# A change to a kernel

A Trainium2 kernel in raw Bass. Each change is traced through the code before it is run; then its result is given, and at the end why.

## The inputs

The reference program's inputs, by name, type and shape:

~~~text
L0_attn_a_x: float32 [16, 512, 128]
L0_attn_a_Wqkv: float32 [384, 128]
L0_attn_a_bqkv: float32 [384]
L0_attn_a_Wo: float32 [128, 128]
L0_attn_a_bo: float32 [128]
L0_attn_a_wq: float32 [8]
L0_attn_a_wk: float32 [8]
L0_attn_b_w_qkv: float32 [384, 128]
L0_attn_b_b_qkv: float32 [384]
L0_attn_b_w1_write: float32 [64, 128]
L0_attn_b_w2_write: float32 [64, 128]
L0_attn_b_w1_read: float32 [64, 128]
L0_attn_b_w2_read: float32 [64, 128]
L0_attn_b_w_out: float32 [128, 128]
L0_attn_b_b_out: float32 [128]
L0_attn_b_decay_logits: float32 [16]
L0_attn_b_bias_scale: float32 [16]
L0_ffn_router_w: float32 [8, 128]
L0_ffn_router_b: float32 [8]
L0_ffn_temperature: float32 [1]
L0_ffn_wg: float32 [8, 128, 256]
L0_ffn_wp: float32 [8, 128, 256]
L0_ffn_wo: float32 [8, 256, 128]
L1_attn_a_W_qkv: float32 [128, 384]
L1_attn_a_W_out: float32 [128, 128]
L1_attn_a_rel_emb: float32 [32, 16]
L1_attn_b_Wq: float32 [1024, 128]
L1_attn_b_Wk: float32 [1024, 128]
L1_attn_b_Wv: float32 [1024, 128]
L1_attn_b_Wo: float32 [128, 1024]
L1_attn_b_bo: float32 [128]
L1_attn_b_q_scale: float32 [16, 1, 64]
L1_attn_b_k_scale: float32 [16, 1, 64]
L1_ffn_Ws: float32 [128, 8]
L1_ffn_bs: float32 [8]
L1_ffn_W1: float32 [8, 128, 512]
L1_ffn_b1: float32 [8, 512]
L1_ffn_W2: float32 [8, 512, 128]
L1_ffn_b2: float32 [8, 128]
~~~

## The kernel

This version passes the check below. Parts that the changes do not touch are left out, as marked.

~~~python
from contextlib import ExitStack
import numpy as np
import concourse.bass as bass
from concourse import mybir
from concourse.alu_op_type import AluOpType as ALU
ACT = mybir.ActivationFunctionType
F32 = mybir.dt.float32
BF16 = mybir.dt.bfloat16
I32 = mybir.dt.int32
AX_X = mybir.AxisListType.X
AX_XY = mybir.AxisListType.XY
RMAX = bass.bass_isa.ReduceOp.max
P = 128
D = 128
S = 512
TPB = S // P
H = 16
DH = D // H
ALL_PAIRS = (3, 3, 3)
LARGE_PAIRS = (3, 2, 1)
G = 4
# ... lines 22 to 28 left out
def layout_constants():
# ... lines 30 to 39 left out
    b = np.searchsorted(BUCKET_STARTS, np.abs(rel), side="right") + 16 * (rel > 0)
    oh = np.zeros((P, 512))
    oh[b, np.arange(512)] = 1.0
    c["bucket"] = oh
    far = np.zeros((P, 8))
# ... lines 45 to 50 left out
    part = np.zeros((P, 3))
    for j in range(3):
        part[4 * j:4 * j + 4, j] = 1.0
    c["part"] = part
    own = np.zeros((P, 512))
    for j in range(3):
        for kb in range(TPB):
            own[4 * j + kb, kb * P:(kb + 1) * P] = 1.0
    c["own"] = own
    e = p % 8
    c["same_expert"] = (e[:, None] == e[None, :])
    c["earlier"] = (e[:, None] == e[None, :]) & ((p // 8)[:, None] < (p // 8)[None, :])
    t, b = np.arange(TPB)[:, None], np.arange(16)[None, :]
    c["tile"] = np.tile((TPB * b + t).reshape(1, -1), (P, 1))
# ... lines 65 to 70 stand in the diff
for _n, _v in layout_constants().items():
    CONST_AT[_n] = (_at, _v.shape[1])
    _at += _v.shape[1]
CONST_COLS = _at
def pack_constants():
    return np.concatenate([v.astype(np.float32) for v in layout_constants().values()], axis=1)
def const(A, name):
    o, n = CONST_AT[name]
    return A["consts"][:, o:o + n]
class Semaphores:
    def __init__(self, nc, ctx):
        self.nc, self.ctx, self.by_name = nc, ctx, {}
    def __call__(self, name):
        if name not in self.by_name:
            self.by_name[name] = self.ctx.enter_context(self.nc.semaphore(name))
        return self.by_name[name]
    def fresh(self, name):
        return self.ctx.enter_context(self.nc.semaphore(name))
    def clear(self):
        with self.nc.Block() as block:
            @block.sync
            def _(sp):
                for s in self.by_name.values():
                    sp.sem_clear(s)
class Chain:
    def __init__(self, eng, sem):
        self.eng, self.sem, self.n = eng, sem, 0
    def restart(self):
        self.eng.sem_clear(self.sem)
        self.n = 0
    def __call__(self, instruction):
        self.n += 1
        instruction.then_inc(self.sem, 1)
        self.eng.wait_ge(self.sem, self.n)
# ... lines 105 to 108 left out
    link(nc.vector.scalar_tensor_tensor(out=t, in0=y, scalar=-0.5, in1=y, op0=ALU.mult, op1=ALU.mult))
    link(nc.vector.tensor_tensor(t, t, v, ALU.mult))
    link(nc.vector.scalar_tensor_tensor(out=y, in0=t, scalar=1.5, in1=y, op0=ALU.add, op1=ALU.mult))
def rsqrt(nc, link, y, v, t):
    rsqrt_guess(nc, link, y, v)
    for _ in range(4):
# ... lines 115 to 118 left out
def statistics(nc, link, x, st, tiles):
    for t in range(tiles):
        last = nc.vector.bn_stats(st[:, t, 0:6], x[:, t, :])
    link(last)
    for t in range(tiles):
        last = nc.vector.bn_aggr(st[:, t, 6:8], st[:, t, 0:6])
    link(last)
    link(nc.vector.tensor_scalar(st[:, :, 8], st[:, :, 7], 1e-5, None, ALU.add))
    rsqrt(nc, link, st[:, :, 9], st[:, :, 8], st[:, :, 10])
def normalise(nc, xn, x, st):
    for t in range(TPB):
        last = nc.vector.tensor_scalar(xn[:, t, :], x[:, t, :], st[:, t, 6:7], st[:, t, 9:10],
                                       ALU.subtract, ALU.mult)
    return last
def rows(ap):
    return ap.partition_broadcast(P)
def narrow_attention(nc, sem, A, X, kind, NB, w, safe=SAFE):
    rms, decay, relative = kind == "rms", kind == "decay", kind == "relative"
    natural = relative
    ctx = ExitStack()
    with ctx:
        def sb(name, shape, dt=F32):
            return ctx.enter_context(nc.sbuf_tensor(f"{name}_{kind}", shape, dt))
        def ps(name, shape):
            return ctx.enter_context(nc.psum_tensor(f"{name}_{kind}", shape, F32))
# ... lines 144 to 152 left out
        T = NB * TPB
        ident = sb("ident", [P, P])
# ... lines 155 to 158 left out
        stats = sb("stats", [P, T, 12])
# ... lines 160 to 162 left out
        xn = sq[:, 0:TPB * D].rearrange("p (t d) -> p t d", d=D) if decay else sb("xn", [P, TPB, D])
# ... lines 164 to 177 left out
        flag = sb("flag", [1, 1], I32)
        R = H * TPB
# ... lines 180 to 218 left out
            ends = sb("ends", [12, 2, H])
# ... lines 220 to 228 left out
        bench = ps("bench", [P, S])
        scr = nc.dram_tensor(f"scratch_{kind}", (PARTS, 3 * DH, H, S), BF16, kind="Internal").ap()
        by_part = [scr[i].rearrange("(d j) h t -> j d h t", j=3) if i % 2 else
                   scr[i].rearrange("(j d) h t -> j d h t", j=3) for i in range(PARTS)]
        if relative:
            bias_rows = nc.dram_tensor("bias_rows", (H, 512), F32, kind="Internal").ap()
        no_shift = nc.dram_tensor(f"no_shift_{kind}", (3, H, S), BF16, kind="Internal").ap()
        shifts = nc.dram_tensor(f"shifts_{kind}", (3, H * TPB, P), BF16, kind="Internal").ap()
        loaded, setup_pe, setup_act, setup_dve = sem("loaded"), sem("setup_pe"), sem("setup_act"), sem("setup_dve")
# ... lines 238 to 241 left out
        stats_ready, xn_ready, xT_filled, xT_ready = sem("stats_ready"), sem("xn_ready"), sem("xT_filled"), sem("xT_ready")
# ... lines 243 to 254 left out
        sums_ready, pool_seen = sem("sums_ready"), sem("pool_seen")
# ... lines 256 to 259 left out
        zT_ready, y_filled, x_updated, dve_step = sem("zT_ready"), sem("y_filled"), sem("x_updated"), sem("dve_step")
# ... lines 261 to 268 left out
        loads = [(ident[:], const(A, "ident"))]
# ... lines 270 to 459 left out
        block = nc.Block()
# ... lines 461 to 1201 left out
def feed_forward(nc, sem, A, X, kind, NB, w, uid):
    top2 = kind == "top2"
    E = 8
    T = NB * TPB
    PE_ROWS = NB * E
    KEEP = NB * S // E
    FC = 2 if top2 else 4
    ctx = ExitStack()
    with ctx:
        def sb(name, shape, dt=F32):
            return ctx.enter_context(nc.sbuf_tensor(f"{name}_{uid}", shape, dt))
        def ps(name, shape):
            return ctx.enter_context(nc.psum_tensor(f"{name}_{uid}", shape, F32))
        ident = sb("ident", [P, P])
        xnT = sb("xnT", [P, NB * S]) if top2 else None
        xn = sb("xn", [P, 2, TPB, D])
        xt = sb("xt", [P, S])
        stats = sb("stats", [P, T, 12])
        gate = sb("gate", [P, TPB, NB, E])
        gate2 = sb("gate2", [PE_ROWS, S])
        work = sb("work", [P, TPB, NB, E])
        work2 = sb("work2", [PE_ROWS, S])
        pick = sb("pick", [P, TPB, NB, E])
        tok = sb("tok", [P, 4, T])
        col = sb("col", [P, 8])
        colT = sb("colT", [P, 4], I32)
        rb = sb("rb", [P, E])
        rw = sb("rw", [P, E])
        temp = sb("temp", [P, 1])
        rank = sb("rank", [P, E])
        if top2:
            rw_raw = sb("rw_raw", [E, D])
            up = sb("up", [P, 2, E, FC * P])
            relu = sb("relu", [P, 2, S])
        else:
            JT = KEEP // P
            up = sb("up", [P, 2, FC * P])
            down = sb("down", [P, 2, FC, D])
# ... lines 1240 to 1243 left out
            ones = sb("ones", [PE_ROWS, S])
            same = sb("same", [P, P])
            earlier = sb("earlier", [P, P])
            tile = sb("tile", [P, T])
            index = sb("index", [P, 16])
            count = sb("count", [P, P])
            place = sb("place", [P, T, E], I32)
            cut = sb("cut", [P, T, E], I32)
# ... lines 1252 to 1263 left out
            xg = sb("xg", [P, 2, JT, D])
            xgT = sb("xgT", [P, 2, KEEP])
            hid = sb("hid", [P, 2, FC, KEEP])
            yg = sb("yg", [P, 2, JT, D])
            xn_rows = nc.dram_tensor(f"xn_rows_{uid}", (NB * S, D), F32, kind="Internal").ap()
            x_rows = nc.dram_tensor(f"x_rows_{uid}", (NB * S, D), F32, kind="Internal").ap()
        if top2:
            down = sb("down", [P, E, FC, D])
            hid = sb("hid", [P, 2, FC, S])
        hbank = ps("hbank", [P, 2, 2, S])
        ybank = ps("ybank", [P, 2, S])
        bench = ps("bench", [P, S])
        small = ps("small", [P, S])
        loaded, setup_pe, setup_done = sem("loaded"), sem("setup_pe"), sem("setup_done")
        xn_ready, xT_filled, xT_ready = sem("xn_ready"), sem("xT_filled"), sem("xT_ready")
        sc_filled, sc_drained, dve_step = sem("sc_filled"), sem("sc_drained"), sem("dve_step")
        v_out, a_out, p_out = sem("v_out"), sem("a_out"), sem("p_out")
        up_filled, relu_ready, hid_ready = sem("up_filled"), sem("relu_ready"), sem("hid_ready")
        y_filled, y_added = sem("y_filled"), sem("y_added")
        counted, summed, big_loaded = sem("counted"), sem("summed"), sem("big_loaded")
# ... lines 1284 to 1290 left out
        xg_turned, xgT_ready, yg_ready = sem("xg_turned"), sem("xgT_ready"), sem("yg_ready")
# ... lines 1292 to 1295 left out
        pool_seen, bias_ready = sem("pool_seen"), sem("bias_ready")
# ... lines 1297 to 1299 left out
        loads = [(ident[:], const(A, "ident")), (rank[:], const(A, "rank")), (rb[:], rows(A[w["rb"]]))]
# ... lines 1301 to 1312 left out
        block = nc.Block()
# ... lines 1314 to 1361 left out
            def _(act):
                with act.Fori(0, NB) as b:
                    act.wait_ge(xT_filled, b + 2)
                    act.wait_ge(sc_filled, 1 + b)
                    if top2:
                        act.wait_ge(p_out, 1 + b)
                    nc.scalar.copy(xt[:], bench[:]).then_inc(xT_ready, 1)
            if top2:
                @block.gpsimd
                def _(pool):
                    with pool.Fori(0, NB) as b:
                        pool.wait_ge(xT_ready, b + 2)
                        nc.gpsimd.tensor_copy(xnT[:, bass.ds(b * S, S)], xt[:]).then_inc(p_out, 1)
# ... lines 1375 to 1401 left out
                def take_scores(b):
                    dve.wait_ge(sc_filled, b + 2)
                    g = gate[:, :, bass.ds(b, 1), :].rearrange("p t b e -> p t (b e)")
                    nc.vector.tensor_tensor(g, small[:, 0:TPB * E].rearrange("p (t e) -> p t e", e=E),
                                            rb[:].unsqueeze(1).to_broadcast([P, TPB, E]), ALU.add).then_inc(sc_drained, 1)
# ... lines 1407 to 1415 left out
        flat = [g[:].rearrange("p t b e -> p (t b) e") for g in (gate, work, pick)]
        G1, W1, K1 = flat
        def over_e(v):
            return v.unsqueeze(2).to_broadcast([P, T, E])
        block = nc.Block()
        with block:
            @block.tensor
            def _(pe):
                def to_rows(n):
                    pe.wait_ge(v_out, n)
                    for t in range(TPB):
                        last = nc.tensor.transpose(bench[0:PE_ROWS, t * P:(t + 1) * P],
                                                   gate[:, t].rearrange("p b e -> p (b e)"), ident[:])
                    last.then_inc(p_out, 1)
                def to_tokens(n, src=gate2):
                    pe.wait_ge(v_out, n)
                    for t in range(TPB):
                        last = nc.tensor.transpose(bench[:, t * PE_ROWS:(t + 1) * PE_ROWS],
                                                   src[:, t * P:(t + 1) * P], ident[0:PE_ROWS, 0:PE_ROWS])
                    last.then_inc(p_out, 1)
# ... lines 1436 to 1485 left out
            def _(dve):
                link = Chain(dve, dve_step)
                link.restart()
                def from_rows(n, dst=gate2):
                    dve.wait_ge(p_out, base + n)
                    link(nc.vector.tensor_copy(dst[:], bench[0:PE_ROWS, :]))
                def from_tokens(n):
                    dve.wait_ge(p_out, base + n)
                    link(nc.vector.tensor_copy(gate[:].rearrange("p t b e -> p (t b e)"),
                                               bench[:, 0:TPB * PE_ROWS]))
# ... lines 1496 to 1536 left out
                else:
# ... lines 1538 to 1544 left out
                    R = slice(0, PE_ROWS)
# ... lines 1546 to 1743 left out
        block = nc.Block()
        with block:
            @block.sync
            def _(sp):
                def do(i, e, u):
                    sp.wait_ge(y_filled, i * 4 + 1)
                    sp.dma_start(up[:, u, :], w1_of[:, bass.ds(e, 1), :].rearrange("d e f -> d (e f)")
                                 ).then_inc(weights[u], 16)
                    sp.dma_start(down[:, u], w2_of[:, bass.ds(e, 1)].rearrange("f e c d -> f (e c) d")
                                 ).then_inc(weights[u], 16)
                pair(sp, do)
                sp.wait_ge(scattered, 16 * JT * E)
                sp.dma_start(X[:], x_rows.rearrange("(i p) d -> p i d", p=P)).then_inc(x_back, 16)
                sp.wait_ge(x_back, 16)
# ... lines 1758 to 1789 left out
            def _(pe):
                def do(i, e, u):
# ... lines 1792 to 1810 left out
                    for half in range(2):
# ... lines 1812 to 1821 left out
                        last.then_inc(y_filled, 1)
                pair(pe, do)
            @block.scalar
            def _(act):
                def do(i, e, u):
                    act.wait_ge(bias_ready, e + 1)
                    for half in range(2):
                        for c in range(FC):
                            act.wait_ge(up_filled, e * (2 * FC) + (half * FC + c + 1))
                            act.wait_ge(y_filled, i * 4 + 1)
                            n = half * FC + c
                            nc.scalar.activation(
                                hid[:, u, c, half * S:(half + 1) * S], hbank[:, n % 4 // 2, n % 2, :],
                                ACT.Gelu_apprx_tanh, bias=b1[:, u, c:c + 1]).then_inc(hid_ready, 1)
                pair(act, do)
            @block.vector
            def _(dve):
                def do(i, e, u):
                    dve.wait_ge(y_filled, i * 4 + 1)
                    nc.vector.tensor_copy(b1[:, u, :], b1T[:, bass.ds(e * FC, FC)]).then_inc(bias_ready, 1)
                    for half in range(2):
                        dve.wait_ge(xg_turned, e * 2 + (half + 2))
                        nc.vector.tensor_copy(xgT[:, u, half * S:(half + 1) * S], bench[:]).then_inc(xgT_ready, 1)
                    dve.wait_ge(added, e + 1)
                    for half in range(2):
                        dve.wait_ge(y_filled, e * 2 + (half + 2))
                        for j in range(HALF):
                            at = HALF * half + j
                            last = nc.vector.tensor_scalar(
                                yg[:, u, at, :], ybank[:, half, j * D:(j + 1) * D],
# ... lines 1852 to 1857 stand in the diff
    ctx = ExitStack()
    with ctx:
        def sb(name, shape, dt=F32):
            return ctx.enter_context(nc.sbuf_tensor(f"{name}_wide", shape, dt))
        def ps(name, shape):
            return ctx.enter_context(nc.psum_tensor(f"{name}_wide", shape, F32))
        ident = sb("ident", [P, P])
        wT = sb("wT", [P, 3, H * W])
# ... lines 1866 to 1869 left out
        xn = sb("xn", [P, TPB, D])
        stats = sb("stats", [P, TPB, 12])
# ... lines 1872 to 1878 left out
        ones = sb("ones", [P, W])
# ... lines 1880 to 1886 left out
        bench = ps("bench", [P, 2, S])
        loaded, setup_pe, setup_act, setup_dve = sem("loaded"), sem("setup_pe"), sem("setup_act"), sem("setup_dve")
        xn_ready, xT_filled, xT_ready = sem("xn_ready"), sem("xT_filled"), sem("xT_ready")
# ... lines 1890 to 1895 left out
        y_filled, x_updated, dve_step = sem("y_filled"), sem("x_updated"), sem("dve_step")
        raw = prob[:].rearrange("p a b c -> p (a b c)")
        QR = 3 * C * D
        loads = [(ident[:], const(A, "ident")), (bo_t[:], rows(A[w["bo"]])),
# ... lines 1900 to 1905 left out
        block = nc.Block()
        with block:
            @block.sync
            def _(sp):
                for dst, src in loads:
                    sp.dma_start(dst, src).then_inc(loaded, 16)
                sp.wait_ge(loaded, 16 * len(loads))
# ... lines 1913 to 1926 left out
            def _(act):
                flat = wT[:].rearrange("p i o -> p (i o)")
                for n in range(C):
                    act.wait_ge(setup_pe, n + 1)
                    dst = flat[:, n * S:(n + 1) * S] if n < 6 else \
                        woT[:].rearrange("p c d -> p (c d)")[:, (n - 6) * S:(n - 5) * S]
                    nc.scalar.copy(dst, bench[:, n % 2, :]).then_inc(setup_act, 1)
                act.wait_ge(setup_pe, C + 1)
                nc.scalar.copy(kw[:], obank[:, 0:C]).then_inc(setup_act, 1)
            @block.vector
            def _(dve):
                link = Chain(dve, dve_step)
                link.restart()
                dve.sem_inc(y_filled, 1)
                link(nc.vector.memset(ones[:], 1.0))
                dve.wait_ge(loaded, 16 * len(loads))
                nc.vector.scalar_tensor_tensor(out=scales[:, 0, :], in0=scales[:, 0, :], scalar=W ** -0.5,
                                               in1=scales[:, 1, :], op0=ALU.mult, op1=ALU.mult).then_inc(setup_dve, 1)
# ... lines 1945 to 2009 left out
        block = nc.Block()
        with block:
# ... lines 2012 to 2149 left out
            def _(dve):
                link = Chain(dve, dve_step)
                def do(b, step, *a):
# ... lines 2153 to 2177 left out
                    if step == "SUM":
                        Q, i = a
                        dve.wait_ge(exp_done, b * UNITS + (4 * Q + i + 2))
                        first = prob[:, Q % 2, 0, :] if i == 0 else sums[:, Q % 2, :]
# ... lines 2182 to 2186 left out
                    if step == "Z":
# ... lines 2188 to 2190 left out
                        if Q == 0 and not at_start(c, 0):
                            dve.wait_ge(y_filled, c + 1)
                        link(nc.vector.reciprocal(rinv[:], rbank[:]))
                        nc.vector.tensor_tensor(zT[:, Q, :], obank[:], rinv[:], ALU.mult).then_inc(z_ready, 1)
                        dve.wait_ge(z_ready, c * C + (Q + 1))
                    if step == "Y":
                        dve.wait_ge(y_filled, o + 2)
                        xo = X[:, bass.ds(o * TPB, TPB), :]
                        link(nc.vector.tensor_tensor(xo, xo, bo_t[:].unsqueeze(1).to_broadcast([P, TPB, D]), ALU.add))
# ... lines 2200 to 2203 left out
def model(nc, A, out, NB=16, stages=8):
    x = A["L0_attn_a_x"].rearrange("b (t p) d -> p (b t) d", p=P)
    y = out.rearrange("b (t p) d -> p (b t) d", p=P)
    with ExitStack() as ctx:
        X = ctx.enter_context(nc.sbuf_tensor("X", [P, NB * TPB, D], F32))
        sem = Semaphores(nc, ctx)
        x_loaded = ctx.enter_context(nc.semaphore("x_loaded"))
        with nc.Block() as block:
            @block.sync
            def _(sp):
                for b in range(NB):
                    sp.dma_start(X[:, b * TPB:(b + 1) * TPB, :], x[:, b * TPB:(b + 1) * TPB, :]).then_inc(x_loaded, 16)
                sp.wait_ge(x_loaded, 16 * NB)
        phases = [
# ... lines 2218 to 2231 stand in the diff
                wqkv="L1_attn_a_W_qkv", wo="L1_attn_a_W_out", emb="L1_attn_a_rel_emb")),
            lambda: feed_forward(nc, sem, A, X, "choice", NB, dict(
                rw="L1_ffn_Ws", rb="L1_ffn_bs", w1="L1_ffn_W1", b1="L1_ffn_b1", w2="L1_ffn_W2",
                b2="L1_ffn_b2"), "choice_a"),
            lambda: wide_attention(nc, sem, A, X, NB, dict(
                wq="L1_attn_b_Wq", wk="L1_attn_b_Wk", wv="L1_attn_b_Wv", wo="L1_attn_b_Wo", bo="L1_attn_b_bo",
                qs="L1_attn_b_q_scale", ks="L1_attn_b_k_scale")),
            lambda: feed_forward(nc, sem, A, X, "choice", NB, dict(
                rw="L1_ffn_Ws", rb="L1_ffn_bs", w1="L1_ffn_W1", b1="L1_ffn_b1", w2="L1_ffn_W2",
                b2="L1_ffn_b2"), "choice_b"),
        ]
        run = range(stages) if isinstance(stages, int) else stages
# ... lines 2244 to 2246 left out
        with nc.Block() as block:
            @block.sync
            def _(sp):
                for b in range(NB):
                    sp.dma_start(y[:, b * TPB:(b + 1) * TPB, :], X[:, b * TPB:(b + 1) * TPB, :]).then_inc(x_loaded, 16)
                sp.wait_ge(x_loaded, 32 * NB)
def kernel(**inputs):
# ... lines 2254 to 2262 left out
    shape = inputs["L0_attn_a_x"].shape
# ... lines 2264 to 2267 left out
~~~

## The check

Each version is built for the chip and then run in the instruction-level simulator with its race detector on. The run must end, and the outputs must be finite and agree with the reference within bounds. A version can fail by a data race, a semaphore race, a deadlock, NaN or inf, wrong values, a read of memory that it has not written, or a refusal by the build. The simulator fills memory that was never written with NaN and refuses most reads of bytes that still belong to an earlier tile.

## Change 1, to the kernel above

~~~diff
--- before.py
+++ after.py
@@ -65,6 +65,10 @@
     c["index"] = np.tile(p[:, None], (1, 16))
     c["count"] = np.tile(np.arange(P), (P, 1))
     c["rank"] = np.tile(8.0 - np.arange(8), (P, 1))
+    lower, higher = np.triu_indices(8, 1)
+    key = 16 * lower + higher
+    c["pairs"] = np.tile(np.concatenate([16 * (8 - lower) + 8 - higher, np.diff(key, prepend=0)]), (P, 1))
+    c["until"] = (p[:, None] >= p[None, :])
     return c
 CONST_AT = {}
 _at = 0
@@ -1852,6 +1856,469 @@
                                 prob[:, bass.ds(e, 1), at:at + 1].rearrange("p e x -> p (e x)"), None, ALU.mult)
                         last.then_inc(yg_ready, 1)
                 pair(dve, do)
+def pair_feed_forward(nc, sem, A, X, NB, w, uid):
+    E = 8
+    FC = 2
+    T = NB * TPB
+    ROWS = NB * E
+    NQ = E * (E - 1) // 2
+    RING = 4
+    WR = 3
+    BLOCKS = -(-((NB * S + NQ * (P - 1)) // P) // RING) * RING
+    C = D + 4
+    GATES, TOKEN = D, D + 2
+    CH = NQ // 4
+    CW = CH * T
+    GROUP = 4
+    ctx = ExitStack()
+    with ctx:
+        def sb(name, shape, dt=F32):
+            return ctx.enter_context(nc.sbuf_tensor(f"{name}_{uid}", shape, dt))
+        def ps(name, shape):
+            return ctx.enter_context(nc.psum_tensor(f"{name}_{uid}", shape, F32))
+        ident = sb("ident", [P, P])
+        xng = sb("xng", [P, T * C])
+        xn = xng[:].rearrange("p (i c) -> p i c", c=C)
+        back = xng[:, 0:T * D].rearrange("p (i d) -> p i d", d=D)
+        xt = sb("xt", [P, 2, S])
+        stats = sb("stats", [P, T, 12])
+        gate = sb("gate", [P, TPB, NB, E])
+        gate2 = sb("gate2", [ROWS, S])
+        work = sb("work", [P, TPB, NB, E])
+        work2 = sb("work2", [ROWS, S])
+        pick = sb("pick", [P, TPB, NB, E])
+        tok = sb("tok", [P, 10, T])
+        col = sb("col", [P, 8])
+        rb = sb("rb", [P, E])
+        rw = sb("rw", [P, E])
+        temp = sb("temp", [P, 1])
+        rank = sb("rank", [P, E])
+        rw_raw = sb("rw_raw", [E, D])
+        up = sb("up", [P, 2, E, FC * P])
+        down = sb("down", [P, E, FC, D])
+        tile = sb("tile", [P, T])
+        index = sb("index", [P, 16])
+        count = sb("count", [P, P])
+        pairs = sb("pairs", [P, 2, NQ])
+        until = sb("until", [P, P])
+        untilb = sb("untilb", [P, P], BF16)
+        onesb = sb("onesb", [P, P], BF16)
+        ones = sb("ones", [P, CW])
+        blank = sb("blank", [P, C])
+        member = sb("member", [P, NQ, T], BF16)
+        place = sb("place", [P, NQ, T])
+        spot = sb("spot", [P, T])
+        spots = sb("spots", [P, T], I32)
+        held = sb("held", [P, 6, NQ])
+        heldi = sb("heldi", [P, NQ], I32)
+        owner = sb("owner", [1, BLOCKS, NQ])
+        ownkey = sb("ownkey", [1, BLOCKS])
+        ownint = sb("ownint", [1, BLOCKS], I32)
+        experts = sb("experts", [1, BLOCKS, 2], I32)
+        xg = sb("xg", [P, RING, C])
+        pair_up = sb("pair_up", [P, WR, 2, 2, FC * P])
+        relu = sb("relu", [P, 2, 2 * FC * P])
+        hid = sb("hid", [P, 2, 2 * FC * P])
+        part = sb("part", [P, 2, D])
+        yg = sb("yg", [P, RING, D])
+        gbank = ps("gbank", [P, 2, S])
+        pbank = ps("pbank", [P, 2, S])
+        ybank = ps("ybank", [P, 2, S])
+        bench = ps("bench", [P, 2, S])
+        xg_rows = nc.dram_tensor(f"xg_rows_{uid}", (BLOCKS * P, C), F32, kind="Internal").ap()
+        y_rows = nc.dram_tensor(f"y_rows_{uid}", (NB * S + P, D), F32, kind="Internal").ap()
+        loaded, setup_pe, setup_done = sem("loaded"), sem("setup_pe"), sem("setup_done")
+        big_loaded, blank_ready, blanked = sem("big_loaded"), sem("blank_ready"), sem("blanked")
+        xn_ready, xT_filled, xT_ready = sem("xn_ready"), sem("xT_filled"), sem("xT_ready")
+        sc_filled, sc_drained, dve_step = sem("sc_filled"), sem("sc_drained"), sem("dve_step")
+        v_out, a_out, p_out = sem("v_out"), sem("a_out"), sem("p_out")
+        members, totals, before, spots_ready = sem("members"), sem("totals"), sem("before"), sem("spots_ready")
+        rows_placed, experts_ready, pool_seen = sem("rows_placed"), sem("experts_ready"), sem("pool_seen")
+        fetched = [sem(f"fetched{u}") for u in range(RING)]
+        y_sent = [sem(f"y_sent{u}") for u in range(RING)]
+        xg_turned, xgT_ready, up_filled, hid_ready = sem("xg_turned"), sem("xgT_ready"), sem("up_filled"), sem("hid_ready")
+        lower_up, higher_up = sem("lower_up"), sem("higher_up")
+        relu_ready = sem("relu_ready")
+        y_filled, part_ready, yg_ready, x_added = sem("y_filled"), sem("part_ready"), sem("yg_ready"), sem("x_added")
+        y_back = [sem(f"y_back{g}") for g in range(NB // GROUP)]
+        loads = [(ident[:], const(A, "ident")), (rank[:], const(A, "rank")), (rb[:], rows(A[w["rb"]])),
+                 (rw_raw[:], A[w["rw"]]), (temp[:], rows(A[w["temp"]])), (index[:], const(A, "index")),
+                 (tile[:], const(A, "tile")), (count[:], const(A, "count")),
+                 (pairs[:].rearrange("p a q -> p (a q)"), const(A, "pairs")), (until[:], const(A, "until"))]
+        big = [(up[:, 0], A[w["wg"]].rearrange("e d f -> d e f")), (up[:, 1], A[w["wp"]].rearrange("e d f -> d e f"))]
+        for e in range(E):
+            big += [(down[:, e], A[w["w2"]][e].rearrange("(c f) d -> f c d", f=P))]
+        flat = [g[:].rearrange("p t b e -> p (t b) e") for g in (gate, work, pick)]
+        G1, W1, K1 = flat
+        def over_e(v):
+            return v.unsqueeze(2).to_broadcast([P, T, E])
+        def by_row(v):
+            return v.rearrange("p (b t) -> p t b", t=TPB)
+        def by_tile(v):
+            return v.rearrange("p (t b) -> p t b", t=TPB)
+        count_banks = [ybank[:, 0, 0:CW], ybank[:, 1, 0:CW], bench[:, 0, 0:CW], bench[:, 1, 0:CW]]
+        until_banks = [gbank[:, 0, 0:CW], gbank[:, 1, 0:CW], pbank[:, 0, 0:CW], pbank[:, 1, 0:CW]]
+        block = nc.Block()
+        with block:
+            @block.sync
+            def _(sp):
+                for dst, src in loads:
+                    sp.dma_start(dst, src).then_inc(loaded, 16)
+                sp.wait_ge(blank_ready, 1)
+                sp.dma_start(xg_rows.rearrange("(k p) c -> p k c", p=P),
+                             blank[:].unsqueeze(1).to_broadcast([P, BLOCKS, C])).then_inc(blanked, 16)
+                for dst, src in big:
+                    sp.dma_start(dst, src).then_inc(big_loaded, 16)
+                def fetch(k, u):
+                    sp.dma_start(xg[:, u, :], xg_rows[bass.ds(k * P, P), :]).then_inc(fetched[u], 16)
+                sp.wait_ge(rows_placed, 16 * T)
+                for u in range(RING):
+                    fetch(u, u)
+                with sp.Fori(0, BLOCKS // RING - 1) as i:
+                    for u in range(RING):
+                        sp.wait_ge(y_sent[u], i * 16 + 16)
+                        fetch(i * RING + (RING + u), u)
+                for u in range(RING):
+                    sp.wait_ge(y_sent[u], 16 * (BLOCKS // RING))
+                in_rows = y_rows[0:NB * S].rearrange("(i p) d -> p i d", p=P)
+                for g in range(NB // GROUP):
+                    at = slice(g * GROUP * TPB, (g + 1) * GROUP * TPB)
+                    sp.dma_start(back[:, at], in_rows[:, at]).then_inc(y_back[g], 16)
+                sp.wait_ge(big_loaded, 16 * len(big))
+            @block.tensor
+            def _(pe):
+                pe.wait_ge(loaded, 16 * len(loads))
+                nc.tensor.transpose(ybank[:, 0, 0:E], rw_raw[:], ident[0:E, 0:E]).then_inc(setup_pe, 1)
+                pe.wait_ge(setup_done, 1)
+                def scores(b):
+                    pe.wait_ge(xT_ready, b + 1)
+                    if b >= 2:
+                        pe.wait_ge(sc_drained, b - 1)
+                    for t in range(TPB):
+                        last = nc.tensor.matmul(ybank[:, b % 2, t * E:(t + 1) * E], xt[:, b % 2, t * P:(t + 1) * P], rw[:],
+                                                start=True, stop=True)
+                    last.then_inc(sc_filled, 1)
+                for b in range(NB):
+                    pe.wait_ge(xn_ready, b + 1)
+                    if b >= 2:
+                        pe.wait_ge(xT_ready, b - 1)
+                    for t in range(TPB):
+                        last = nc.tensor.transpose(bench[:, b % 2, t * P:(t + 1) * P], xn[:, b * TPB + t, 0:D], ident[:])
+                    last.then_inc(xT_filled, 1)
+                    if b:
+                        scores(b - 1)
+                scores(NB - 1)
+                def to_rows(n):
+                    pe.wait_ge(v_out, n)
+                    for t in range(TPB):
+                        last = nc.tensor.transpose(bench[0:ROWS, 0, t * P:(t + 1) * P],
+                                                   gate[:, t].rearrange("p b e -> p (b e)"), ident[:])
+                    last.then_inc(p_out, 1)
+                def to_tokens(n):
+                    pe.wait_ge(v_out, n)
+                    for t in range(TPB):
+                        last = nc.tensor.transpose(bench[:, 0, t * ROWS:(t + 1) * ROWS],
+                                                   gate2[:, t * P:(t + 1) * P], ident[0:ROWS, 0:ROWS])
+                    last.then_inc(p_out, 1)
+                for i in range(3):
+                    to_rows(5 * i + 3)
+                    to_tokens(5 * i + 5)
+                pe.wait_ge(members, 1)
+                chunks = member[:].rearrange("p (c q) t -> p c (q t)", c=4)
+                for c in range(4):
+                    nc.tensor.matmul(count_banks[c], onesb[:], chunks[:, c], start=True, stop=True).then_inc(totals, 1)
+                for c in range(4):
+                    nc.tensor.matmul(until_banks[c], untilb[:], chunks[:, c], start=True, stop=True).then_inc(before, 1)
+                def turn(k):
+                    pe.wait_ge(fetched[k % RING], 16 * (k // RING + 1))
+                    if k >= 2:
+                        pe.wait_ge(xgT_ready, k - 1)
+                    nc.tensor.transpose(bench[:, k % 2, 0:P], xg[:, k % RING, 0:D], ident[:]).then_inc(xg_turned, 1)
+                def rise(k):
+                    pe.wait_ge(xgT_ready, k + 1)
+                    pe.wait_ge(lower_up, k + 1)
+                    pe.wait_ge(higher_up, k + 1)
+                    if k >= 2:
+                        pe.wait_ge(hid_ready, k - 1)
+                    for m, bank in enumerate((gbank, pbank)):
+                        for j in range(2):
+                            for c in range(FC):
+                                at = (j * FC + c) * P
+                                last = nc.tensor.matmul(
+                                    bank[:, k % 2, at:at + P], pair_up[:, k % WR, m, j, c * P:(c + 1) * P],
+                                    xt[:, k % 2, 0:P], start=True, stop=True, skip_group_check=True)
+                    last.then_inc(up_filled, 1)
+                def fall(k):
+                    pair = [pe.value_load(experts[0:1, k, j:j + 1], min_val=0, max_val=E - 1) for j in range(2)]
+                    pe.wait_ge(hid_ready, k + 1)
+                    if k >= 2:
+                        pe.wait_ge(yg_ready, k - 1)
+                    for j in range(2):
+                        for c in range(FC):
+                            at = (j * FC + c) * P
+                            last = nc.tensor.matmul(
+                                ybank[:, k % 2, j * D:(j + 1) * D], hid[:, k % 2, at:at + P],
+                                down[:, bass.ds(pair[j], 1), c, :].rearrange("p e d -> p (e d)"),
+                                start=(c == 0), stop=(c == FC - 1), skip_group_check=True)
+                    last.then_inc(y_filled, 1)
+                pe.wait_ge(spots_ready, 1)
+                pe.wait_ge(experts_ready, 1)
+                pe.wait_ge(big_loaded, 16 * len(big))
+                turn(0)
+                turn(1)
+                rise(0)
+                for k in range(1, BLOCKS):
+                    if k + 1 < BLOCKS:
+                        turn(k + 1)
+                    rise(k)
+                    fall(k - 1)
+                fall(BLOCKS - 1)
+            @block.scalar
+            def _(act):
+                for b in range(NB):
+                    act.wait_ge(xT_filled, b + 1)
+                    if b >= 2:
+                        act.wait_ge(sc_filled, b - 1)
+                    nc.scalar.copy(xt[:, b % 2, :], bench[:, b % 2, :]).then_inc(xT_ready, 1)
+                for i in range(3):
+                    act.wait_ge(v_out, 5 * i + 1)
+                    nc.scalar.activation(W1, G1, ACT.Exp).then_inc(a_out, 1)
+                    act.wait_ge(v_out, 5 * i + 2)
+                    nc.scalar.activation(tok[:, 1, :], tok[:, 1, :], ACT.Ln).then_inc(a_out, 1)
+                    act.wait_ge(v_out, 5 * i + 4)
+                    nc.scalar.activation(work2[:], gate2[:], ACT.Exp, bias=col[0:ROWS, 1:2],
+                                         accum_out=col[0:ROWS, 2:3]).then_inc(a_out, 1)
+                    act.wait_ge(a_out, 4 * i + 3)
+                    nc.scalar.activation(col[0:ROWS, 3:4], col[0:ROWS, 2:3], ACT.Ln).then_inc(a_out, 1)
+                act.wait_ge(v_out, 16)
+                nc.scalar.activation(G1, G1, ACT.Exp).then_inc(a_out, 1)
+                def copy_turned(k):
+                    act.wait_ge(xg_turned, k + 1)
+                    if k >= 2:
+                        act.wait_ge(up_filled, k - 1)
+                    nc.scalar.copy(xt[:, k % 2, 0:P], bench[:, k % 2, 0:P]).then_inc(xgT_ready, 1)
+                def rectify(k):
+                    act.wait_ge(up_filled, k + 1)
+                    if k >= 2:
+                        act.wait_ge(hid_ready, k - 1)
+                    nc.scalar.activation(relu[:, k % 2, :], gbank[:, k % 2, :], ACT.Relu).then_inc(relu_ready, 1)
+                def lower_part(k):
+                    act.wait_ge(y_filled, k + 1)
+                    if k >= 2:
+                        act.wait_ge(yg_ready, k - 1)
+                    nc.scalar.activation(part[:, k % 2, :], ybank[:, k % 2, 0:D], ACT.Copy,
+                                         scale=xg[:, k % RING, GATES:GATES + 1]).then_inc(part_ready, 1)
+                def bring_lower(k):
+                    e = act.value_load(experts[0:1, k, 0:1], min_val=0, max_val=E - 1)
+                    if k >= WR:
+                        act.wait_ge(up_filled, k - WR + 1)
+                    nc.scalar.copy(pair_up[:, k % WR, :, 0, :],
+                                   up[:, :, bass.ds(e, 1), :].rearrange("p m e f -> p m (e f)")).then_inc(lower_up, 1)
+                act.wait_ge(experts_ready, 1)
+                act.wait_ge(big_loaded, 16 * len(big))
+                bring_lower(0)
+                bring_lower(1)
+                copy_turned(0)
+                copy_turned(1)
+                rectify(0)
+                for k in range(2, BLOCKS):
+                    bring_lower(k)
+                    copy_turned(k)
+                    rectify(k - 1)
+                    lower_part(k - 2)
+                rectify(BLOCKS - 1)
+                lower_part(BLOCKS - 2)
+                lower_part(BLOCKS - 1)
+            @block.gpsimd
+            def _(pool):
+                pool.wait_ge(blanked, 16)
+                pool.wait_ge(spots_ready, 1)
+                for i in range(T):
+                    b, t = i // TPB, i % TPB
+                    at = t * NB + b
+                    nc.gpsimd.indirect_dma_start(
+                        xg_rows, bass.IndirectOffsetOnAxis(ap=spots[:, at:at + 1], axis=0), xn[:, i, :],
+                        None).then_inc(rows_placed, 16)
+                for k in range(BLOCKS):
+                    pool.wait_ge(yg_ready, k + 1)
+                    nc.gpsimd.indirect_dma_start(
+                        y_rows, bass.IndirectOffsetOnAxis(ap=xg[:, k % RING, TOKEN:TOKEN + 1].bitcast(I32), axis=0),
+                        yg[:, k % RING, :], None).then_inc(y_sent[k % RING], 16)
+            @block.vector
+            def _(dve):
+                link = Chain(dve, dve_step)
+                link.restart()
+                dve.wait_ge(loaded, 16 * len(loads))
+                link(nc.vector.memset(blank[:], 0.0))
+                nc.vector.tensor_scalar(blank[:, TOKEN:TOKEN + 1].bitcast(I32), index[:, 0:1], float(NB * S), None,
+                                        ALU.add).then_inc(blank_ready, 1)
+                nc.vector.tensor_copy(untilb[:], until[:])
+                nc.vector.memset(onesb[:], 1.0)
+                nc.vector.memset(ones[:], 1.0)
+                link(nc.vector.tensor_scalar(temp[:], temp[:], 0.1, None, ALU.max))
+                link(nc.vector.reciprocal(temp[:], temp[:]))
+                dve.wait_ge(setup_pe, 1)
+                nc.vector.tensor_copy(rw[:], ybank[:, 0, 0:E]).then_inc(setup_done, 1)
+                def gather_statistics(g):
+                    at = slice(g * GROUP * TPB, (g + 1) * GROUP * TPB)
+                    statistics(nc, link, X[:, at], stats[:, at], GROUP * TPB)
+                def normalise_x(b):
+                    for i in range(b * TPB, (b + 1) * TPB):
+                        last = nc.vector.tensor_scalar(xn[:, i, 0:D], X[:, i, :], stats[:, i, 6:7], stats[:, i, 9:10],
+                                                       ALU.subtract, ALU.mult)
+                    last.then_inc(xn_ready, 1)
+                def take_scores(b):
+                    dve.wait_ge(sc_filled, b + 1)
+                    nc.vector.tensor_tensor(gate[:, :, b, :], ybank[:, b % 2, 0:TPB * E].rearrange("p (t e) -> p t e", e=E),
+                                            rb[:].unsqueeze(1).to_broadcast([P, TPB, E]), ALU.add).then_inc(sc_drained, 1)
+                gather_statistics(0)
+                for b in range(NB):
+                    normalise_x(b)
+                    if b >= 2:
+                        take_scores(b - 2)
+                    if b % GROUP == 1 and b // GROUP + 1 < NB // GROUP:
+                        gather_statistics(b // GROUP + 1)
+                take_scores(NB - 2)
+                take_scores(NB - 1)
+                dve.wait_ge(sc_drained, NB)
+                def from_rows(n):
+                    dve.wait_ge(p_out, n)
+                    link(nc.vector.tensor_copy(gate2[:], bench[0:ROWS, 0, :]))
+                def from_tokens(n):
+                    dve.wait_ge(p_out, n)
+                    link(nc.vector.tensor_copy(gate[:].rearrange("p t b e -> p (t b e)"), bench[:, 0, 0:TPB * ROWS]))
+                link(nc.vector.tensor_scalar(G1, G1, temp[:, 0:1], None, ALU.mult))
+                for i in range(3):
+                    link(nc.vector.reduce_max(tok[:, 0, :], G1, AX_X))
+                    nc.vector.tensor_tensor(G1, G1, over_e(tok[:, 0, :]), ALU.subtract).then_inc(v_out, 1)
+                    dve.wait_ge(a_out, 4 * i + 1)
+                    nc.vector.reduce_sum(tok[:, 1, :], W1, AX_X).then_inc(v_out, 1)
+                    dve.wait_ge(a_out, 4 * i + 2)
+                    nc.vector.tensor_tensor(G1, G1, over_e(tok[:, 1, :]), ALU.subtract).then_inc(v_out, 1)
+                    from_rows(2 * i + 1)
+                    link(nc.vector.reduce_max(col[0:ROWS, 0:1], gate2[:], AX_X))
+                    nc.vector.tensor_scalar(col[0:ROWS, 1:2], col[0:ROWS, 0:1], -1.0, None, ALU.mult).then_inc(v_out, 1)
+                    dve.wait_ge(a_out, 4 * i + 4)
+                    link(nc.vector.tensor_tensor(col[0:ROWS, 4:5], col[0:ROWS, 0:1], col[0:ROWS, 3:4], ALU.add))
+                    nc.vector.tensor_scalar(gate2[:], gate2[:], col[0:ROWS, 4:5], None, ALU.subtract).then_inc(v_out, 1)
+                    from_tokens(2 * i + 2)
+                dve.sem_inc(v_out, 1)
+                dve.wait_ge(a_out, 13)
+                link(nc.vector.reduce_sum(tok[:, 0, :], G1, AX_X))
+                link(nc.vector.tensor_scalar(tok[:, 0, :], tok[:, 0, :], 1e-8, None, ALU.add))
+                link(nc.vector.reciprocal(tok[:, 1, :], tok[:, 0, :]))
+                link(nc.vector.tensor_tensor(W1, G1, over_e(tok[:, 1, :]), ALU.mult))
+                r = rank[:].unsqueeze(1).to_broadcast([P, T, E])
+                first, first_at, second, second_at, spare, spare2, flag, flag2 = (tok[:, i, :] for i in range(2, 10))
+                for best, best_at in ((first, first_at), (second, second_at)):
+                    link(nc.vector.reduce_max(best, W1, AX_X))
+                    link(nc.vector.tensor_tensor(K1, W1, over_e(best), ALU.is_equal))
+                    link(nc.vector.tensor_tensor(K1, K1, r, ALU.mult))
+                    link(nc.vector.reduce_max(best_at, K1, AX_X))
+                    if best is first:
+                        link(nc.vector.tensor_tensor(K1, K1, over_e(best_at), ALU.is_equal))
+                        link(nc.vector.scalar_tensor_tensor(out=W1, in0=K1, scalar=-4.0, in1=W1,
+                                                            op0=ALU.mult, op1=ALU.add))
+                link(nc.vector.tensor_tensor(spare, first_at, second_at, ALU.max))
+                link(nc.vector.tensor_tensor(spare2, first_at, second_at, ALU.min))
+                link(nc.vector.scalar_tensor_tensor(out=spare, in0=spare, scalar=16.0, in1=spare2,
+                                                    op0=ALU.mult, op1=ALU.add))
+                nc.vector.tensor_tensor(member[:], spare.unsqueeze(1).to_broadcast([P, NQ, T]),
+                                        pairs[:, 0, :].unsqueeze(2).to_broadcast([P, NQ, T]),
+                                        ALU.is_equal).then_inc(members, 1)
+                scaled = [tok[:, 0, :], tok[:, 1, :]]
+                link(nc.vector.tensor_tensor(scaled[0], first, second, ALU.add))
+                link(nc.vector.tensor_scalar(scaled[0], scaled[0], 1e-8, None, ALU.add))
+                link(nc.vector.reciprocal(scaled[1], scaled[0]))
+                link(nc.vector.tensor_tensor(first, first, scaled[1], ALU.mult))
+                link(nc.vector.tensor_tensor(second, second, scaled[1], ALU.mult))
+                link(nc.vector.tensor_tensor(flag, first_at, second_at, ALU.is_gt))
+                link(nc.vector.tensor_tensor(flag2, first_at, second_at, ALU.is_lt))
+                for j, (a, b) in enumerate(((flag, flag2), (flag2, flag))):
+                    link(nc.vector.tensor_tensor(scaled[0], first, a, ALU.mult))
+                    link(nc.vector.tensor_tensor(scaled[1], second, b, ALU.mult))
+                    link(nc.vector.tensor_tensor(by_row(xn[:, :, GATES + j]), by_tile(scaled[0]), by_tile(scaled[1]),
+                                                 ALU.add))
+                link(nc.vector.scalar_tensor_tensor(out=by_row(xn[:, :, TOKEN].bitcast(I32)), in0=by_tile(tile[:]),
+                                                    scalar=float(P), in1=index[:, 0:1].unsqueeze(2).to_broadcast([P, TPB, NB]),
+                                                    op0=ALU.mult, op1=ALU.add))
+                link(nc.vector.memset(by_row(xn[:, :, TOKEN + 1]), 0.0))
+                in_chunks = place[:].rearrange("p (c q) t -> p c (q t)", c=4)
+                for c in range(4):
+                    dve.wait_ge(totals, c + 1)
+                    last = nc.vector.tensor_tensor_scan(in_chunks[:, c], ones[:], count_banks[c], 0.0, ALU.mult, ALU.add)
+                link(last)
+                ends, held_before, number, starts, upto = (held[:, i, :] for i in range(5))
+                link(nc.vector.memset(held_before, 0.0))
+                link(nc.vector.tensor_copy(held_before.rearrange("p (c q) -> p c q", c=4)[:, :, 1:CH],
+                                           place[:].rearrange("p (c q) t -> p c q t", c=4)[:, :, 0:CH - 1, T - 1]))
+                link(nc.vector.tensor_tensor(number, place[:, :, T - 1], held_before, ALU.subtract))
+                link(nc.vector.tensor_scalar(heldi[:], number, float(P - 1), None, ALU.add))
+                link(nc.vector.tensor_scalar(heldi[:], heldi[:], P.bit_length() - 1, None, ALU.arith_shift_right))
+                link(nc.vector.tensor_copy(number, heldi[:]))
+                link(nc.vector.tensor_tensor_scan(upto, ones[:, 0:NQ], number, 0.0, ALU.mult, ALU.add))
+                link(nc.vector.tensor_tensor(starts, upto, number, ALU.subtract))
+                link(nc.vector.scalar_tensor_tensor(out=ends, in0=starts, scalar=float(P), in1=held_before,
+                                                    op0=ALU.mult, op1=ALU.subtract))
+                link(nc.vector.tensor_tensor(place[:], place[:], ends.unsqueeze(2).to_broadcast([P, NQ, T]), ALU.add))
+                for c in range(4):
+                    dve.wait_ge(before, c + 1)
+                    last = nc.vector.tensor_tensor(in_chunks[:, c], in_chunks[:, c], until_banks[c], ALU.subtract)
+                link(last)
+                link(nc.vector.tensor_tensor(place[:], place[:], member[:], ALU.mult))
+                link(nc.vector.reduce_sum(spot[:], place[:].rearrange("p q t -> p t q"), AX_X))
+                nc.vector.tensor_copy(spots[:], spot[:]).then_inc(spots_ready, 1)
+                link(nc.vector.tensor_tensor(owner[:], starts[0:1].unsqueeze(1).to_broadcast([1, BLOCKS, NQ]),
+                                             count[0:1, 0:BLOCKS].unsqueeze(2).to_broadcast([1, BLOCKS, NQ]), ALU.is_le))
+                link(nc.vector.tensor_tensor(owner[:], owner[:], pairs[0:1, 1, :].unsqueeze(1).to_broadcast(
+                    [1, BLOCKS, NQ]), ALU.mult))
+                link(nc.vector.reduce_sum(ownkey[:], owner[:], AX_X))
+                link(nc.vector.tensor_copy(ownint[:], ownkey[:]))
+                link(nc.vector.tensor_scalar(experts[:, :, 0], ownint[:], 4, None, ALU.arith_shift_right))
+                nc.vector.tensor_scalar(experts[:, :, 1], ownint[:], 15, None, ALU.bitwise_and).then_inc(experts_ready, 1)
+                for g in range(NB // GROUP):
+                    at = slice(g * GROUP * TPB, (g + 1) * GROUP * TPB)
+                    last = nc.vector.tensor_tensor(X[:, at], X[:, at], xn[:, at, 0:D], ALU.add)
+                last.then_inc(x_added, 1)
+                def hidden(k):
+                    dve.wait_ge(relu_ready, k + 1)
+                    if k >= 2:
+                        dve.wait_ge(y_filled, k - 1)
+                    nc.vector.tensor_tensor(hid[:, k % 2, :], relu[:, k % 2, :], pbank[:, k % 2, :], ALU.mult
+                                            ).then_inc(hid_ready, 1)
+                def both_parts(k):
+                    dve.wait_ge(part_ready, k + 1)
+                    if k >= RING:
+                        dve.wait_ge(y_sent[k % RING], 16 * (k // RING))
+                    nc.vector.scalar_tensor_tensor(out=yg[:, k % RING, :], in0=ybank[:, k % 2, D:2 * D],
+                                                   scalar=xg[:, k % RING, GATES + 1:GATES + 2], in1=part[:, k % 2, :],
+                                                   op0=ALU.mult, op1=ALU.add).then_inc(yg_ready, 1)
+                def bring_higher(k):
+                    e = dve.value_load(experts[0:1, k, 1:2], min_val=0, max_val=E - 1)
+                    if k >= WR:
+                        dve.wait_ge(up_filled, k - WR + 1)
+                    nc.vector.tensor_copy(pair_up[:, k % WR, :, 1, :],
+                                          up[:, :, bass.ds(e, 1), :].rearrange("p m e f -> p m (e f)")
+                                          ).then_inc(higher_up, 1)
+                dve.wait_ge(experts_ready, 1)
+                dve.wait_ge(big_loaded, 16 * len(big))
+                bring_higher(0)
+                bring_higher(1)
+                hidden(0)
+                for k in range(1, BLOCKS):
+                    if k + 1 < BLOCKS:
+                        bring_higher(k + 1)
+                    hidden(k)
+                    both_parts(k - 1)
+                both_parts(BLOCKS - 1)
+                dve.wait_ge(x_added, 1)
+                for g in range(NB // GROUP):
+                    dve.wait_ge(y_back[g], 16)
+                    for b in range(g * GROUP, (g + 1) * GROUP):
+                        at = slice(b * TPB, (b + 1) * TPB)
+                        last = nc.vector.tensor_tensor(X[:, at], X[:, at], back[:, at], ALU.add)
+                last.then_inc(x_added, 1)
+                dve.wait_ge(x_added, 2)
 def wide_attention(nc, sem, A, X, NB, w):
     W = 64
     C = H * W // P
@@ -2218,14 +2685,14 @@
             lambda: narrow_attention(nc, sem, A, X, "rms", NB, dict(
                 wqkv="L0_attn_a_Wqkv", bqkv="L0_attn_a_bqkv", wo="L0_attn_a_Wo", bo="L0_attn_a_bo",
                 wq="L0_attn_a_wq", wk="L0_attn_a_wk")),
-            lambda: feed_forward(nc, sem, A, X, "top2", NB, dict(
+            lambda: pair_feed_forward(nc, sem, A, X, NB, dict(
                 rw="L0_ffn_router_w", rb="L0_ffn_router_b", temp="L0_ffn_temperature", wg="L0_ffn_wg",
                 wp="L0_ffn_wp", w2="L0_ffn_wo"), "top2_a"),
             lambda: narrow_attention(nc, sem, A, X, "decay", NB, dict(
                 wqkv="L0_attn_b_w_qkv", bqkv="L0_attn_b_b_qkv", wo="L0_attn_b_w_out", bo="L0_attn_b_b_out",
                 w1w="L0_attn_b_w1_write", w2w="L0_attn_b_w2_write", w1r="L0_attn_b_w1_read",
                 w2r="L0_attn_b_w2_read", decay="L0_attn_b_decay_logits", scale="L0_attn_b_bias_scale")),
-            lambda: feed_forward(nc, sem, A, X, "top2", NB, dict(
+            lambda: pair_feed_forward(nc, sem, A, X, NB, dict(
                 rw="L0_ffn_router_w", rb="L0_ffn_router_b", temp="L0_ffn_temperature", wg="L0_ffn_wg",
                 wp="L0_ffn_wp", w2="L0_ffn_wo"), "top2_b"),
             lambda: narrow_attention(nc, sem, A, X, "relative", NB, dict(
~~~

### Trace

1. Hunks in order.
   - Constants: adds `pairs` (56 columns) and `until` (128 columns).
   - New `pair_feed_forward`: about 45 SBUF tensors, four PSUM tensors of two banks each, DRAM `xg_rows` and `y_rows`, one block, all five engines.
   - Phase list: both "top2" calls now go to it.

2. Sizes. NB=16 gives T=64, ROWS=128, NQ=28. The row bound is 8192+3556=11748, and 11748//128=91, so BLOCKS=92. C=132, CH=7, CW=448. SBUF: X 32768, `xng` 33792, `up` 16384, `pair_up` 12288, `owner` 10304, `down` 8192, `place` 7168, the rest about 45 KB; about 166 KB in all against 208 KiB. PSUM is exactly eight banks; CW=448 fp32 fits one. `count[0:1, 0:BLOCKS]` needs 92 of 128 columns.

3. Score pipeline. PE at b transposes into `bench[:, b%2]` after `xT_ready` b-1, then runs `scores(b-1)`. ACT reuses `xt[:, b%2]` after `sc_filled` b-1. `scores(b)` waits `sc_drained` b-1, which is `take_scores(b-2)`. At b=2, DVE normalises 2 and waits `sc_filled` 1, given by `scores(0)` in PE trip 1. At b=15, `scores(14)` and then `scores(15)` follow. The router transpose in `ybank[:, 0]` is closed by `pe.wait_ge(setup_done, 1)`.

4. Sinkhorn counts. Each trip adds five to `v_out`; PE waits 5i+3 and 5i+5. ACT adds four to `a_out`, matching 4i+1, 4i+2 and 4i+4. `dve.sem_inc(v_out, 1)` makes 16 after the linked `from_tokens`, and ACT's last Exp makes `a_out` 13. No wait is left short.

5. Does `member` match one pair per token? Rank is 8-e, so the lower expert has the larger rank; `spare` = 16*max+min equals 16*(8-lower)+8-higher. The -4.0 on the first choice keeps the second distinct. One q matches.

6. Placement. `onesb` matmuls give each tile's totals; the scan runs over (q t) per chunk. `held_before` is 0 at each chunk's first q, otherwise the previous q's end, so `number` is the pair's count. Adding 127 and shifting by `P.bit_length() - 1` = 7 rounds up to blocks. `until` as lhsT gives, at m, the members with k >= m; subtracting leaves those strictly earlier, a zero-based spot. Adding `starts`*128 minus `held_before` places it in the pair's blocks, below 11776. The owner sum telescopes to the last key whose start is <= k; key[0]=1 gives experts 0 and 1; trailing blocks get 103, that is 6 and 7. In range.

7. Bank reuse here. Count banks are `ybank` and `bench`; their earlier readers finish before `members`. Until banks are `gbank` and `pbank`, fresh in this phase. DVE reads all before `spots_ready`, and PE waits it before `turn(0)`. PE writing until banks while DVE reads count banks uses different banks.

8. Rows. `spots` column t*NB+b pairs with `xn[:, i]`, i=b*4+t. `tile` at (t,b) is 4b+t, so TOKEN=128*i+p, agreeing with `y_rows` read as "(i p) d". GATES/TOKEN columns are linked before `spots_ready`. Pool waits `blanked` first, so scattered rows land after blanks, and sync waits all 1024 of `rows_placed` before fetching. Every `xg_rows` byte is written by then.

9. Main pipeline, deadlock question. PE trip k: `turn(k+1)`, `rise(k)`, `fall(k-1)`. At k=3, `turn(4)` needs `fetch(4)`, hence `y_sent[0]` 16, hence `both_parts(0)`: DVE trip 1 after `hidden(1)`, which needs `rectify(1)` (ACT trip 2, after PE `rise(1)`), and `lower_part(0)`, which needs `fall(0)` of PE trip 1. All precede PE trip 3. In general `turn(k+1)` needs block k-3, whose `fall` ran in trip k-2. Last: `turn(91)` at k=90 needs block 87 done; `rise(91)`, `fall(90)`, `fall(91)` follow. ACT ends with `rectify(91)` and both remaining `lower_part`s. No cycle.

10. Slot reuse. `pair_up` slot k%3 waits `up_filled` k-2, `rise(k-3)`. `xt` waits `rise(k-2)`; `relu` and the up banks wait `hidden(k-2)`; `hid` waits `fall(k-2)`; `part` and `ybank` wait `both_parts(k-2)`. ACT and DVE share a `ybank` bank, but DVE waits `part_ready` k+1. `yg` and `xg` slots wait `y_sent` of k-4. In `fall`, the j=1 start clears bits only after the j=0 group has finished, so its sums stand.

11. Are the scatters into `y_rows` ordered? Pool waits only `yg_ready` k+1. Real tokens are unique. Padding rows carry 8192+p, so two padded blocks closer than four apart name the same spare rows; fully blank trailing blocks do so whenever they exist. The Trainium skill (DMA: Bandwidth & Descriptors) states that DMAs through one engine are not ordered without the completion semaphore. Blocks k and k+4 are ordered by `y_sent`; k and k+1 are not. The written values are zeros (gates 0), and no one reads rows past `NB * S`. So values cannot suffer, but a detector that resolves indirect destinations and treats the Pool queue as unordered would report it. The printed lines do not show how indirect destinations are treated. This stays open.

12. Last reads. `back` overlies `xn`. Its loads follow all `y_sent`, which follow every `both_parts`, issued on DVE after the `X + xn` adds; the scatters from `xn` ended at `rows_placed`. DVE waits each `y_back[g]`. All 8192 rows were scattered once.

13. Operands. Pointer scalars and offsets are [P,1]; GPSIMD touches no PSUM; each VectorE instruction has at most one PSUM input (`hidden` reads `relu` in SBUF; `both_parts` reads only `ybank`). bf16 matmul operands match. The unrolled `value_load`s (184 on PE) rely on register handling that is not printed. The semaphore total is not shown either; it grows by roughly two dozen.

14. Weighing. Arithmetic, counts, ring reuse and aliasing all close. The riskiest new access is the repeated spare rows of `y_rows`; values close through `in_rows = y_rows[0:NB * S]`, the ordering does not. It is the first candidate for failure, as a DRAM race. The forecast is a pass, with B as the main alternative.

Verdict before the run: it passes the check (chance of passing: 62 in 100).

### Result

The version failed with a data race.

~~~text
RaceCondition: Single-core race (core 0)
WRITE(y_rows_top2_a) without proper synchronization with prior op WRITE(y_rows_top2_a) that updates y_sent3 to 320, but this WRITE only waited on y_sent3 >= 304. Both are SDMA packets (numbered per (queue, engine) ring, over the whole run, in the order their producers registered them): prior is packet #143 on SWDGE queue 0 (qPoolDynamic) engine 2; current is packet #144 on SWDGE queue 0 (qPoolDynamic) engine 2: same ring (engine 2), but no packet from #143 up to (not including) #144 carries DMB or WB, and a bit on the later packet itself orders nothing before it. Remedy: DMB or WB on the earli [cut]
Prior Instruction I-13077 :  PL DMACopy out=[dt.float32@y_rows_top2_a_set:[[128, 8320], [1, 128]]] in=[dt.float32@yg_top2_a_set+384:[[512, 128], [1, 128]], dt.int32@xg_top2_a_set+526:[[528, 128], [1, 1]], R[Pool_last_index_13075]] queue=qPoolDynamic mode=Copy oob_is_err=True cce_op=AluOpType.bypass single_packet=False ant_dge_precooked=False  update:S[y_sent3]+=16
Current Instruction I-13081 :  PL DMACopy out=[dt.float32@y_rows_top2_a_set:[[128, 8320], [1, 128]]] in=[dt.float32@yg_top2_a_set:[[512, 128], [1, 128]], dt.int32@xg_top2_a_set+130:[[528, 128], [1, 1]], R[Pool_last_index_13079]] queue=qPoolDynamic mode=Copy oob_is_err=True cce_op=AluOpType.bypass single_packet=False ant_dge_precooked=False  update:S[y_sent0]+=16
~~~

## Trying a fix

Step 11 found it. `y_sent3` 320 closes block 79 (packet #143); block 80 (#144, `y_sent0`) inherits only 304, block 75, through `both_parts(79)`. Both name spare rows. Pool must wait for each preceding scatter, which orders every pair in `y_rows`. The message's remedy is cut.

~~~diff
--- before.py
+++ after.py
@@ -2142,4 +2142,6 @@
                 for k in range(BLOCKS):
                     pool.wait_ge(yg_ready, k + 1)
+                    if k:
+                        pool.wait_ge(y_sent[(k - 1) % RING], 16 * ((k - 1) // RING + 1))
                     nc.gpsimd.indirect_dma_start(
                         y_rows, bass.IndirectOffsetOnAxis(ap=xg[:, k % RING, TOKEN:TOKEN + 1].bitcast(I32), axis=0),
~~~

For block 80 the new wait is `y_sent[3]` at 320, the missing count, and the waits chain over all 92 blocks. Each needs only a scatter Pool has already issued, so no cycle arises, and the semaphore's next increment comes after the wait. No space or semaphore is added. The remaining risk is a later fault, such as the `back` loads or the second top2 call, which the first report may have hidden. Chance of passing: 83 in 100.

The patched version deadlocked.

~~~text
DeadlockException: Deadlock detected!
simulate(): machine quiescent with 5 timeline(s) still parked — deadlock:
  The program has branches, so an instruction said to be still to come may never run.
  Core 0: PL is stuck at I-30975 (DMACopy, kernel.py:2146): it waits for descriptor-ring space: Sem184 is 1024 and must be >= 2048.
  Core 0: SP is stuck at I-47016 (FusedRegOps, just before kernel.py:1973): y_sent1 (Sem191) is 192 and must be >= 208. PL I-30975 (DMACopy, kernel.py:2146) would add 16, but PL is stuck at it; 10 more instructions would add to it.
  Core 0: PE is stuck at I-25508 (EventSemaphore, just before kernel.py:2036): fetched1 (Sem187) is 208 and must be >= 224. SP I-22015 (DMACopy, kernel.py:1973) adds 16 on each pass of its loop, and SP is stuck in that loop at I-47016.
[cut]
~~~

### A second try, on top of the first

The first fault is gone; a second, which it hid, shows. Pool waits for descriptor-ring space until Sem184 is 2048. Sem186 would be `fetched0`, counting back from `fetched1` (Sem187), so Sem184 is likely `rows_placed`. Each call adds 16*64 = 1024. `y_sent1` 192 to 208 is block 49; top2_a had already reached block 80, so this is top2_b. `sem` returns one semaphore for both calls, and `clear`, likely called between phases, zeroes it, while the ring's target spans both calls. The change's reuse of that name set this off. `fresh` per call gives the ring's semaphores values that are never reset. `y_sent` is mended too, having the same slip. The message is cut after PE.

~~~diff
--- before.py
+++ after.py
@@ -1934,7 +1934,7 @@
         v_out, a_out, p_out = sem("v_out"), sem("a_out"), sem("p_out")
         members, totals, before, spots_ready = sem("members"), sem("totals"), sem("before"), sem("spots_ready")
-        rows_placed, experts_ready, pool_seen = sem("rows_placed"), sem("experts_ready"), sem("pool_seen")
+        rows_placed, experts_ready, pool_seen = sem.fresh(f"rows_placed_{uid}"), sem("experts_ready"), sem("pool_seen")
         fetched = [sem(f"fetched{u}") for u in range(RING)]
-        y_sent = [sem(f"y_sent{u}") for u in range(RING)]
+        y_sent = [sem.fresh(f"y_sent{u}_{uid}") for u in range(RING)]
         xg_turned, xgT_ready, up_filled, hid_ready = sem("xg_turned"), sem("xgT_ready"), sem("up_filled"), sem("hid_ready")
         lower_up, higher_up = sem("lower_up"), sem("higher_up")
~~~

Each call gets its own five semaphores, outside `by_name` and so never cleared. `rows_placed` reaches 1024 and each `y_sent` 368, which fit both the written waits and a target counted from zero. The order of the scatters stays. The two calls hold ten semaphores instead of five; the total is not printed. A later choice phase could still meet a ring target that rests on a cleared semaphore. A pass remains the likelier end. Chance of passing: 76 in 100.

The patched version passed the check.

The run confirms both patches together; it was not run on a chip. The new wait cures the race and gives up all overlap between neighbouring scatters. "Pool must wait for each preceding scatter" is too strong: a separate set of spare rows for each of the four values of `k % RING` would also do (not run), since `y_sent` orders block k after block k-4. That `clear` runs between phases was guessed from left-out lines, and moving `y_sent` to `fresh` was not tested alone.

## Why change 1 failed

The DMA page of the Trainium skill decides the first fault: one engine's queue does not order two writes without a completion wait. Sharing spare rows is therefore safe only for blocks that such a wait separates. Up to block 89 the rings separate block k from k-2 (`fall(k)` follows `turn(k + 2)`, whose fetch waits for the scatter of block k-2), never from k-1. Before the change the printed Pool code of "top2" only copied `xt` into `xnT`, and no scatter of "top2" is printed.

The second fault follows from the deadlock report. A Pool DMA waits for ring space on the completion semaphore of earlier DMAs, and the count it wants, 2048 where one call of `rows_placed` gives 1024, runs on over both calls. A semaphore that serves such DMAs in two calls must not be set to 0 between them by `sem_clear` alone.

On a chip. The race should be harmless (not run): blank rows have zero data and gates, so both writers store zeros, and `in_rows = y_rows[0:NB * S]` never reads there.

The trace in hindsight. Step 11 found the missing order between neighbouring scatters, then stopped: "This stays open". Step 14 made it the first candidate for failure and still forecast a pass. The check counts unordered accesses to the same DRAM, whether or not the values matter.

Counting would have made the overlap certain. By step 2's bound at most 91 blocks can hold tokens, so block 91 is always wholly blank. Block 90 is wholly blank too, unless all 91 are used. Then 91*128 - 8192 = 3456 rows are padding, the other 27 pairs can take at most 27*127 = 3429 of them, and so the last pair's tail in block 90 is padded. Padding fills a block's tail, so blocks 90 and 91 both name spare row 8192+127, and in the failing version neither scatter waits for the other.

The "closer than four apart" of step 11 does not tell which blocks are unordered: up to block 89, block k waits for k-2 through `turn(k + 2)`, so only neighbours are. Blocks 90 and 91 have no such turn, and wait only for blocks up to 87.

The sums in steps 2 and 6 hold on recount. The second fault was in the change from the start, and the race stopped the run before it. Step 13 asked only how many semaphores there are. Step 1 had noted that both "top2" calls go to the new function, and `Semaphores.__call__` hands both the same semaphore for one name. The question left unasked was whether a semaphore on a Pool scatter may be reset between them; the patched version uses `fresh` instead.

To carry over. When padding rows of a scatter share dump rows, count how many scatters may be in flight and whether two of them must name the same row. A DMA write that nobody reads still races when only queue order stands between it and another DMA's write of the same bytes. When a function that issues Pool DMAs is called twice, check too that their completion semaphores are not reset by `sem_clear` alone between the calls.
